# A change to a kernel

A Trainium2 kernel in raw Bass. Each change is traced through the code before it is run; then its result is given, and at the end why.

## The inputs

From the reference program:

~~~python
kernel_name = 'mk_adaln_d1_jaxref_r8_ce9e51'
~~~

The reference program's inputs, by name, type and shape:

~~~text
L0_attn_x: float32 [8, 512, 128]
L0_attn_W_in: float32 [256, 128]
L0_attn_W_state: float32 [128, 128]
L0_attn_W_dt: float32 [128, 128]
L0_attn_b_dt: float32 [128]
L0_attn_A_log: float32 [128]
L0_attn_W_C: float32 [128, 128]
L0_attn_D: float32 [128]
L0_attn_W_out: float32 [128, 128]
L0_ffn_Wq: float32 [128, 128]
L0_ffn_bq: float32 [128]
L0_ffn_Wk: float32 [128, 128]
L0_ffn_bk: float32 [128]
L0_ffn_Wv: float32 [128, 128]
L0_ffn_bv: float32 [128]
L0_ffn_Wo: float32 [128, 128]
L0_ffn_bo: float32 [128]
L0_ffn_Wg: float32 [128, 8]
L0_ffn_bg: float32 [8]
L0_ffn_W1: float32 [8, 128, 512]
L0_ffn_b1: float32 [8, 512]
L0_ffn_W2: float32 [8, 512, 128]
L0_ffn_b2: float32 [8, 128]
L0_ffn_g1: float32 [128]
L0_ffn_be1: float32 [128]
L0_ffn_g2: float32 [128]
L0_ffn_be2: float32 [128]
L0_c: float32 [8, 128]
L0_wmod: float32 [128, 768]
~~~

## The kernel

This version passes the check below. Parts that the changes do not touch are left out, as marked.

~~~python
import math
from contextlib import ExitStack
import concourse.bass as bass
from concourse import mybir
ALU = mybir.AluOpType
ACT = mybir.ActivationFunctionType
AX = mybir.AxisListType
F32 = mybir.dt.float32
BF16 = mybir.dt.bfloat16
I32 = mybir.dt.int32
P = 128
LN_EPS = 1e-5
# ... lines 13 to 17 left out
K = 2
G4 = 4
LEAD = 14
AHEAD = 5
BACKS = 4
# ... lines 23 to 28 stand in the diff
    def __init__(self, nc, start):
        self.nc, self.at = nc, start
    def place(self, name, shape, dtype=F32):
        size = 2 if dtype is BF16 else 4
        for n in shape[1:]:
            size *= n
        start = (self.at + 31) // 32 * 32
        self.at = start + size
        assert self.at <= self.nc.sbuf_usable_end, (name, self.at)
        return self.nc.alloc_sbuf_tensor_at(name, shape, dtype, offset=start)
def pieces_of(b, B):
    return ((0, 2), (2, 4)) if b == B - 1 else ((0, 4),)
def timetable(B, TB, tiles_of, groups):
    plan = []
# ... lines 43 to 49 left out
    for n in range(4):
        between.setdefault(2 + n, []).append(("regroup", n))
    for wave in range(B + len(first) + 1):
        plan += before_wave.get(wave, [])
        for k in reversed(range(len(first))):
            if 0 <= wave - k < B:
                plan.append((first[k], wave - k))
# ... lines 57 to 63 stand in the diff
    early = {(3, 6): [("h2_stats", 0, 0), ("h2_stats", 0, 1)],
             (4, 4): [("h2_norm", 0, 0), ("h2_norm", 0, 1)],
             (5, 3): [("h2_turn", 0)], (5, 4): [("h2_turn_out", 0)],
             (5, 6): [("rope", 0, 0, 0), ("rope", 0, 0, 1)],
             (6, 2): [("rope_out", 0, 0, 0), ("rope_out", 0, 0, 1)],
             (6, 4): [("rope", 0, 1, 0), ("rope", 0, 1, 1), ("hi", 0, 0), ("stack", 0, 0, 0), ("stack", 0, 0, 1), ("stack", 0, 0, 2)],
# ... lines 70 to 83 left out
    def at(tick, *stage):
        side.setdefault(max(tick, -LEAD), []).append(stage)
# ... lines 86 to 94 left out
    for b in range(1, B):
# ... lines 96 to 105 left out
        for n in range(2):
            at(r - 12 + 10 * n, "hi", b, n)
            for piece in range(3):
                at(r + 1 + 5 * n + piece, "stack", b, n, piece)
        at(r + 2, "v_mm", b)
# ... lines 111 to 116 stand in the diff
        at(r + 8, "ao_turn", b)
        at(r + 9, "ao_turn_out", b)
        at(r + 10, "ao_mm", b)
        at(r + 11, "ao_mm_out", b)
        for half in range(2):
# ... lines 122 to 134 left out
    nt = sum(tiles_of)
# ... lines 136 to 151 left out
    sides = [[stage for stage in rest if stage[0] not in ("ao_mm", "ao_mm_out", "x1_stats", "x1_norm", "x1_turn", "x1_turn_out", "g_mm", "route")],
             [("ao_mm", b), ("ao_mm_out", b), ("x1_stats", b, 0), ("x1_stats", b, 1)], [], [("x1_norm", b, 0), ("x1_norm", b, 1)], [],
             [("x1_turn", b), ("x1_turn_out", b)], [("g_mm", b), ("route", b, 0), ("route", b, 1), ("route", b, 2), ("route", b, 3)]]
    sides += [[("route", b, k) for k in range(k0, k0 + 6)] for k0 in range(4, 22, 6)]
    sides += [[("experts", 1)], [("sort", 1, 0)], [("sort", 1, k) for k in (1, 2, 3)], [("sort", 1, k) for k in (4, 5, 6)], [("sort", 1, 7)]]
# ... lines 157 to 177 stand in the diff
    TB = L // P
    NT = B * TB
    H = 16
    HD = D // H
    E, _, FF = a["W1"].shape
    NF = FF // P
    SCORE_SCALE = float(HD) ** -0.5
    GROUPS = ((0, B - 3), (B - 3, B))
    assert D == P and L == BANK and H == G4 * G4 and 3 * HD < 32
    tiles_of = [(K * L * (hi - lo) + E * (P - 1)) // P for lo, hi in GROUPS]
# ... lines 188 to 195 stand in the diff
    rates_at = plan.index(("rates", 0))
    turns, bank_of, uses, before_of, holder = {}, {}, [0] * 8, {}, {}
    for at, stage in enumerate(plan):
# ... lines 199 to 214 left out
        ring = rings.get(name)
# ... lines 216 to 228 left out
    with ExitStack() as scope:
        signals = {}
        def signal(name):
            if name not in signals:
                signals[name] = scope.enter_context(nc.semaphore(name))
            return signals[name]
# ... lines 235 to 237 left out
        def bank(*stage):
            return psum[:, bank_of[stage][0], :]
# ... lines 240 to 244 left out
        def bank_read(*stage):
            k, n = bank_of[stage]
            return read[k], n
        keep = Region(nc, nc.sbuf_base)
        X = keep.place("X", [P, NT, D])
# ... lines 250 to 262 left out
        Wqkv, cos_t, sin_t, before, Wg, b1c = (consts[:, sum(widths[:n]):sum(widths[:n + 1])] for n in range(len(widths)))
# ... lines 264 to 268 left out
        half = keep.place("half", [P, TB])
        rows8 = keep.place("rows8", [B, 6, D])
        ones = keep.place("ones", [P, P])
        tile_no = keep.place("tile_no_sb", [1, max(tiles_of)])
        hot = [keep.place(f"hot{k}", [P, E, NT]) for k in range(K)]
# ... lines 274 to 290 stand in the diff
        rest_at = keep.at
        ssm = Region(nc, rest_at)
        Wssm = ssm.place("Wssm", [P, 6, D])
        maxima_at = Region(nc, ssm.at - 4 * 4 * D)
# ... lines 295 to 324 left out
        mid = Region(nc, maxima_at.at)
# ... lines 326 to 335 left out
        NTG = max(h - l for l, h in GROUPS) * TB
# ... lines 337 to 341 left out
        picks = mid.place("picks", [P, NTG])
        compared = mid.place("compared", [1, max(tiles_of), E])
        tile_expert = mid.place("tile_expert", [1, max(tiles_of)])
        assert mid.at <= early_at
        tails = Region(nc, rope_at)
        xsT = [tails.place(f"xsT{i}", [P, P]) for i in range(2)]
        act_h = [tails.place(f"act_h{i}", [P, NF, P]) for i in range(2)]
# ... lines 349 to 356 stand in the diff
        assert end.at <= rest_at
        PAIRS = ((0, 0), (0, 1), (0, 2), (1, 0), (1, 1), (2, 0))
        HALF, MAXROW = P // 2, len(PAIRS) * HD
# ... lines 360 to 363 left out
        tiles = lambda t, b: t[:, b * TB:(b + 1) * TB, :]
        flat = lambda ap: ap.rearrange("p i d -> p (i d)")
# ... lines 366 to 370 left out
        def loads_of(j):
            return signal(f"sorted_x_in_{j % AHEAD}"), 16 * (j // AHEAD + 1)
# ... lines 373 to 386 stand in the diff
            in_turn = sorted(range(len(PAIRS)), key=lambda pair: PAIRS[pair][n])
            for at in in_turn[2 * piece:2 * piece + 2]:
                for u in range(2):
                    r0 = HALF * u + HD * at
                    yield (QS, KS)[n][b % 2][r0:r0 + HD, :, :], parts_of[n][HALF * u:HALF * (u + 1), PAIRS[at][n], :]
# ... lines 392 to 408 left out
        def sync_program(sp):
            numbers = {}
            sp.dma_start(first_pack[:, :], a["first_pack"]).then_inc(signal("first_in"), 16)
            sp.dma_start(tiles(X, 0), x_tiles[0]).then_inc(signal("x_in_0"), 16)
            sp.dma_start(Wssm[:, :, :], a["ssm_pack"].rearrange("c (n d) -> c n d", d=D)).then_inc(signal("ssm_in"), 16)
            sp.dma_start(vecs[:, :], a["vecs"]).then_inc(signal("ssm_in"), 16)
            sp.dma_start(row_pack[:, :], a["row_pack"].partition_broadcast(P)).then_inc(signal("ssm_in"), 16)
            sp.dma_start(Wqkv[:, W_O, :], a["consts"][:, W_O * D:(W_O + 1) * D]).then_inc(signal("ssm_in"), 16)
            for b in range(1, B):
                sp.dma_start(tiles(X, b), x_tiles[b]).then_inc(signal(f"x_in_{b}"), 16)
            sp.dma_start(consts[:, 0:W_O * D], a["consts"][:, 0:W_O * D]).then_inc(signal("qkv_in"), 16)
            angles = slice(6 * D, 6 * D + 2 * L)
            for u in range(2):
# ... lines 422 to 434 stand in the diff
                    sp.dma_start(KS[i][r0:r0 + 2, :, :], ones_b[0:HALF, :]).then_inc(signal(f"ones_row_in_{i}"), 16)
            def rates(_):
# ... lines 437 to 442 stand in the diff
                if b >= 2 and n == 0 and piece == 0:
                    sp.wait_ge(*bank_full("score", 64 * (b - 1) - 1))
                if b == 0 and n == 1 and piece < 2:
                    return
                sp.wait_ge(*part_made(b, n, piece))
                for dst, src in stack_parts(b, n, piece):
                    sp.dma_start(dst, src).then_inc(into, 16)
            def send_max(n):
                b, G = unit(n)
                sp.wait_ge(*bank_read("turn_max", n))
                for u in range(2):
                    r0, mine = HALF * u + MAXROW, slice(2 * TB * 2 * u, 2 * TB * 2 * (u + 1))
                    sp.dma_start(QS[b % 2][r0:r0 + 2, 2 * G:2 * G + 2, :], maxT[mine, n % 2, :]).then_inc(signal(f"max_in_{n % 4}"), 16)
            def moe_in(_):
                for e in range(E):
                    sp.dma_start(W2[:, e, :, :], a["W2"][e].rearrange("(f p) d -> p f d", p=P)).then_inc(signal("moe_weights_in"), 16)
                sp.dma_start(b2_rows[:, :, :], a["b2"].partition_broadcast(P)).then_inc(signal("moe_weights_in"), 16)
            def load(j):
                n, at = order[j]
                if at == 0:
# ... lines 463 to 469 stand in the diff
                    sp.wait_ge(signal("tiles_known"), n + 1)
                if j >= W1S:
# ... lines 472 to 491 stand in the diff
            def free(*stage):
                for k, n in before_of[stage]:
# ... lines 494 to 526 left out
            def gate_mm(b):
# ... lines 528 to 531 left out
                pe.matmul(bank("gate_mm", b), Wssm[:, W_GATE, :], hT[:, b, :], start=True, stop=True).then_inc(bank_full("gate_mm", b)[0], 1)
# ... lines 533 to 542 left out
            def attn(_):
                free("attn", 0)
                pe.wait_ge(signal("ssm_in"), 64)
                pe.matmul(bank("attn", 0)[0:B, 0:D], col("bv").to_broadcast([P, B]), Wqkv[:, W_O, :], start=True, stop=True).then_inc(bank_full("attn", 0)[0], 1)
            def dt_mm(b):
# ... lines 548 to 550 left out
                pe.matmul(bank("dt_mm", b), Wfused[:, 1, :], hT[:, b, :], start=True, stop=True).then_inc(bank_full("dt_mm", b)[0], 1)
            def decay(b):
                free("decay", b)
                pe.matmul(bank("decay", b), Wfused[:, 0, :], hT[:, b, :], start=True, stop=True).then_inc(bank_full("decay", b)[0], 1)
# ... lines 555 to 622 left out
            def ao_mm(b):
                free("ao_mm", b)
                pe.wait_ge(*bank_read("ao_turn", b))
                per_tile(lambda i: turned_x[:, i * P:(i + 1) * P], Wqkv[:, W_O, :], "ao_mm", b)
# ... lines 627 to 634 left out
            def sort(n, k):
                if k == 0:
                    nt = (GROUPS[n][1] - GROUPS[n][0]) * TB
# ... lines 638 to 641 left out
                    pe.matmul(bank("sort", n, 0)[:, E * nt:2 * E * nt], ones[:, :], flat_r, start=True, stop=True).then_inc(bank_full("sort", n, 0)[0], 1)
            def turn(j):
                free("turn", j)
                pe.wait_ge(*loads_of(j))
                pe.transpose(bank("turn", j)[:, 0:P], xs[j % AHEAD][:, :], ident[:, :]).then_inc(bank_full("turn", j)[0], 1)
# ... lines 647 to 654 left out
            def down(j):
                n, at = order[j]
                free("down", j)
                pe.wait_ge(*bank_read("up", j))
                if at == 0:
                    pe.wait_ge(signal("tiles_known"), n + 1)
                if j == 0:
                    pe.wait_ge(signal("moe_weights_in"), 16 * (E + 1))
                e = expert_number(numbers, mybir.EngineType.PE, j)
                for f in range(NF):
                    last = pe.matmul(bank("down", j)[:, 0:D], act_h[j % 2][:, f, :], W2[:, bass.ds(e, 1), f, :].rearrange("p o d -> p (o d)"),
                                     start=f == 0, stop=f == NF - 1)
                last.then_inc(bank_full("down", j)[0], 1)
            part = {"x_turn": x_turn, "gate_mm": gate_mm, "mods": mods, "rows8": modulation_rows, "ga_mm": ga_mm, "attn": attn, "rows_mm": rows_mm, "fuse": fuse, "dt_mm": dt_mm, "decay": decay,
# ... lines 669 to 674 left out
        def scalar_program(act):
# ... lines 676 to 679 left out
            def normed(dst, src, root, which):
                for i in which:
                    last = act.activation(dst[:, i, :], src[:, i, :], ACT.Identity, bias=root[:, 1, i:i + 1], scale=root[:, 0, i:i + 1])
                return last
            def x_norm(b):
# ... lines 685 to 688 left out
                normed(xn_a[:, s], tiles(X, b), rstd_a[:, s], range(2)).then_inc(signal("x_normed_1"), 1)
            def h2_norm(b, half):
                act.wait_ge(signal("h2_root_made"), b + 1)
                last = normed(tiles(X1, b), tiles(X, b), rstd_b[:, 0], range(2 * half, 2 * half + 2))
                if half:
                    last.then_inc(signal("h2_normed"), 1)
            def x1_norm(b, half):
                act.wait_ge(signal("x1_root_made"), b + 1)
                last = normed(tiles(X1, b), tiles(X1, b), rstd_b[:, 1], range(2 * half, 2 * half + 2))
# ... lines 698 to 708 stand in the diff
                act.wait_ge(*bank_full("x_turn", b))
                act.activation(hT[:, b, :], bank("x_turn", b), ACT.Identity, bias=modc[:, SA, b:b + 1], scale=modc[:, CA, b:b + 1]).then_inc(bank_read("x_turn", b)[0], 1)
# ... lines 711 to 713 left out
            def rates(_):
# ... lines 715 to 736 left out
            def stack(b, n, piece):
                if b == 0 and n == 1 and piece < 2:
                    act.wait_ge(*part_made(b, n, piece))
# ... lines 740 to 753 left out
            def mid(_):
# ... lines 755 to 790 left out
            part = {"x_turn": x_turn, "gate_mm": gate_mm, "rates": rates, "dt_mm": dt_mm, "dt_soft": dt_soft, "decay": decay, "stack": stack, "h2_turn_out": h2_turn,
# ... lines 792 to 796 left out
        def vector_program(dve):
            numbers, steps = {}, [0]
            step = signal("vector_step")
            def then(instruction):
                steps[0] += 1
                instruction.then_inc(step, 1)
            def held():
                dve.wait_ge(step, steps[0])
# ... lines 805 to 836 left out
            def gate_rows(_):
# ... lines 838 to 849 left out
                dve.scalar_tensor_tensor(out=rows8[:, GA:GB + 1, :], in0=sgn, scalar=-1.0, in1=size, op0=ALU.add, op1=ALU.mult).then_inc(signal("gates_made"), 1)
            def ga_mm(h):
                dve.wait_ge(*bank_full("ga_mm", h))
                dve.wait_ge(signal("ssm_in"), 64)
                dve.tensor_tensor(Wout_b[:, G4 * h:G4 * h + G4, :], bank("ga_mm", h).rearrange("p (j d) -> p j d", d=D), Wssm[:, W_OUT, :].unsqueeze(1).to_broadcast([P, G4, D]), ALU.mult).then_inc(bank_read("ga_mm", h)[0], 1)
# ... lines 855 to 864 left out
            def attn(_):
                dve.wait_ge(*bank_full("attn", 0))
                dve.wait_ge(signal("gates_made"), 1)
                dve.tensor_tensor(rows8[:, SB, :], rows8[:, SB, :], bank("attn", 0)[0:B, 0:D], ALU.add).then_inc(bank_read("attn", 0)[0], 1)
# ... lines 869 to 871 left out
                dve.tensor_tensor(rows8[:, GBE, :], rows8[:, GB, :], row("be2")[0:B, :], ALU.mult).then_inc(signal("rows8_made"), 1)
            def rates(_):
# ... lines 874 to 876 left out
                dve.tensor_scalar(negrate[:, :], rate3[:, 2:3], RATE_EPS, -1.0, ALU.add, ALU.mult).then_inc(signal("rates_made"), 1)
                dve.wait_ge(*bank_full("x_turn", B - 1))
            def decay(b):
# ... lines 880 to 882 left out
                dve.scalar_tensor_tensor(out=dt[:, :], in0=ed[:, :], scalar=-1.0, in1=bank("decay", b), op0=ALU.add, op1=ALU.mult).then_inc(bank_read("decay", b)[0], 1)
# ... lines 884 to 886 left out
            def scan(b):
                dt, ed = dts[b % SDEEP], eds[b % SDEEP]
                dve.wait_ge(*bank_read("decay", b))
                dve.tensor_tensor_scan(dt[:, :], ed[:, :], dt[:, :], 0.0, ALU.mult, ALU.subtract).then_inc(signal("scanned"), 1)
            def y_mm(b):
                dve.wait_ge(*bank_full("y_mm", b))
                dve.tensor_tensor(gate[:, b, :], bank("y_mm", b), gate[:, b, :], ALU.mult).then_inc(bank_read("y_mm", b)[0], 1)
            def o_mm(b):
                dve.wait_ge(*bank_full("o_mm", b))
                dve.tensor_tensor(flat(tiles(X, b)), flat(tiles(X, b)), bank("o_mm", b), ALU.add).then_inc(bank_read("o_mm", b)[0], 1)
# ... lines 897 to 904 left out
            def rope_half(b, n, j):
                dve.wait_ge(*bank_full("rope", b, n, j))
# ... lines 907 to 913 stand in the diff
            def hi(b, n):
                if b == 0:
# ... lines 916 to 919 left out
            def mid(_):
                dve.wait_ge(*bank_read("o_mm", B - 1))
            def maxima(t, part):
# ... lines 923 to 929 left out
                dve.tensor_reduce(whole[:, :, TB * h + q], pair("max", t, 0), AX.X, ALU.max, negate=True).then_inc(bank_read("max", t, 0)[0], 1)
# ... lines 931 to 941 left out
            def collect(n):
# ... lines 943 to 949 left out
                then(dve.reciprocal(rsum[:, :, :].unsqueeze(3), o[:, :, :, HD:HD + 1]))
                held()
                dst = ao[:, b % 2, :, :].rearrange("p i (j r d) -> p i j r d", j=G4, r=G4)[:, :, :, G, :]
                dve.tensor_tensor(dst, o[:, :, :, 0:HD], rsum[:, :, :].unsqueeze(3).to_broadcast([P, TB, G4, HD]), ALU.mult).then_inc(bank_read("collect", n)[0], 1)
            def ao_mm(b):
# ... lines 955 to 961 stand in the diff
                    summed(tiles(X1, b), stats_b[:, 1])
                else:
# ... lines 964 to 966 left out
            def route(b, k):
# ... lines 968 to 972 left out
                here = slice(b * TB, (b + 1) * TB)
                if k == 0:
                    dve.wait_ge(*bank_full("g_mm", b))
                    dve.tensor_tensor(lg[:, :, :], bank("g_mm", b)[:, 0:TB * E].rearrange("p (i e) -> p i e", e=E), erow(bg_row[:, :]), ALU.add).then_inc(bank_read("g_mm", b)[0], 1)
# ... lines 977 to 1019 left out
            def experts(n):
                t0, nt = GROUPS[n][0] * TB, (GROUPS[n][1] - GROUPS[n][0]) * TB
                run = running[:, 0:E * nt].rearrange("p (e i) -> p e i", e=E)
                held()
                dve.tensor_tensor(run, hot[0][:, :, t0:t0 + nt], hot[1][:, :, t0:t0 + nt], ALU.add).then_inc(signal("experts_summed"), 1)
            def sort(n, k):
                b0, b1 = GROUPS[n]
                t0, nt, nj = b0 * TB, (b1 - b0) * TB, tiles_of[n]
# ... lines 1028 to 1031 left out
                if k == 1:
                    dve.wait_ge(*bank_full("sort", n, 0))
                    dve.tensor_copy(flat_c, bank("sort", n, 0)[:, E * nt:2 * E * nt])
                    dve.tensor_copy(ranks[:, 0:E * nt], bank("sort", n, 0)[:, 0:E * nt]).then_inc(bank_read("sort", n, 0)[0], 1)
# ... lines 1036 to 1063 left out
                elif k == 5:
                    held()
                    then(dve.tensor_tensor(flat_r, flat_r, ranks[:, 0:E * nt], ALU.add))
                elif k == 6:
                    for c in range(K):
                        held()
                        then(dve.tensor_tensor(cnt, run, hot[c][:, :, t0:t0 + nt], ALU.mult))
# ... lines 1071 to 1076 stand in the diff
                    last.then_inc(signal("slots_known"), 1)
# ... lines 1078 to 1084 stand in the diff
                    held()
                    then(dve.tensor_scalar(tile_expert[:, 0:nj], tile_expert[:, 0:nj], float(E - 1), None, ALU.min))
                    held()
                    dve.tensor_copy(expert_of[n][:, :], tile_expert[:, 0:nj]).then_inc(signal("tiles_known"), 1)
            def turn(j):
                dve.wait_ge(*bank_full("turn", j))
# ... lines 1091 to 1096 stand in the diff
                    dve.wait_ge(signal("tiles_known"), n + 1)
                e = expert_number(numbers, mybir.EngineType.DVE, j)
                dve.wait_ge(*bank_full("down", j))
                if j == 0:
                    dve.wait_ge(signal("moe_weights_in"), 16 * (E + 1))
# ... lines 1102 to 1107 stand in the diff
                s, t0 = b % 2, b * TB
# ... lines 1109 to 1120 stand in the diff
                    else:
                        last.then_inc(signal("combined"), 1)
                        dve.wait_ge(signal("combined"), b + piece + 1)
                        for i in which:
                            last = dve.bn_stats(stats_c[:, s, i, :], X1[:, t0 + i, :])
                        then(last)
                        if b >= 2:
                            dve.wait_ge(signal("y_normed"), b - 1)
                        held()
# ... lines 1130 to 1138 stand in the diff
                    dve.tensor_tensor(fin[:, s, here, :], fin[:, s, here, :], tiles(X, b)[:, here, :], ALU.add).then_inc(signal("out_made"), 1)
            part = {"x_stats": x_stats, "x_norm_2": x_norm_2, "mods": mods, "gates": gate_rows, "ga_mm": ga_mm, "attn": attn, "rows_out": rows_mm, "fuse": fuse, "rates": rates,
# ... lines 1141 to 1147 stand in the diff
        def gpsimd_program(pool):
            def root(mv, into, made):
                pool.tensor_scalar(into[:, 0, :], mv[:, :, 1], LN_EPS, None, ALU.add)
                pool.tensor_scalar(into[:, 1, :], mv[:, :, 0], -1.0, 1.0, ALU.mult, ALU.mult).then_inc(signal("guard_added"), 1)
                roots[0] += 1
                pool.wait_ge(signal("guard_added"), roots[0])
                pool.tensor_tensor(into[:, 0, :], into[:, 0, :], half[:, 0:into.shape[-1]], ALU.pow).then_inc(signal("root_taken"), 1)
                pool.wait_ge(signal("root_taken"), roots[0])
                pool.tensor_tensor(into[:, 1, :], into[:, 1, :], into[:, 0, :], ALU.mult).then_inc(made, 1)
            roots = [0]
            pool.memset(half[:, :], -0.5).then_inc(signal("half_set"), 1)
# ... lines 1159 to 1172 left out
            def x1_stats(b, half_no):
                if half_no:
                    pool.wait_ge(signal("x1_summed"), b + 1)
                    if b:
# ... lines 1177 to 1183 stand in the diff
                        pool.wait_ge(signal("y_normed"), b - 1)
                    root(mv_c[:, b % 2, here], rstd_c[:, b % 2, :, here], signal("y_root_made"))
# ... lines 1186 to 1189 left out
            def rates(_):
                pool.wait_ge(*bank_full("x_turn", B - 1))
                value_ones(0)
            def skip(b):
                pool.wait_ge(*bank_read("y_mm", b))
                pool.wait_ge(signal("skip_scaled"), b + 1)
                pool.tensor_tensor(gate[:, b, :], gate[:, b, :], hT[:, b, :], ALU.add).then_inc(signal("skip_added"), 1)
            def skip_scale(b):
                pool.wait_ge(*bank_full("decay", b))
                pool.tensor_scalar(hT[:, b, :], hT[:, b, :], col("Dskip"), 1.0, ALU.mult, ALU.mult).then_inc(signal("skip_scaled"), 1)
            def h2_rows(b):
                hs = tiles(X1, b)
                pool.wait_ge(*bank_full("h2_turn", b))
                pool.wait_ge(*bank_read("rows_mm", b))
                pool.tensor_tensor(hs, hs, over_tiles(rows[:, b, CB, :]), ALU.mult).then_inc(signal("h2_scaled"), 1)
                pool.wait_ge(signal("h2_scaled"), b + 1)
                pool.tensor_tensor(hs, hs, over_tiles(rows[:, b, SB, :]), ALU.add).then_inc(signal("h2_made"), 1)
            def hi(b, n):
                pool.wait_ge(*bank_read("rope", b, n, 0))
                pool.wait_ge(*bank_read("rope", b, n, 1))
                pool.tensor_tensor(rope[0][:, :], rope[0][:, :], rope[1][:, :], ALU.add).then_inc(signal("rope_added"), 1)
                parts, made = parts_of[n], 3 * done("hi", b, n) - 2
                if b:
                    pool.wait_ge(signal("rope_added"), done("hi", b, n))
# ... lines 1214 to 1217 left out
                pool.wait_ge(signal("rest_made"), done("hi", b, n))
# ... lines 1219 to 1228 left out
            def mid(_):
                pool.wait_ge(*bank_read("o_mm", B - 1))
                value_ones(1)
            def x1_norm(b, half):
# ... lines 1233 to 1236 left out
                pool.tensor_tensor(x1, x1, over_tiles(row("g1")), ALU.mult).then_inc(signal("x1_scaled"), 1)
                pool.wait_ge(signal("x1_scaled"), b + 1)
                pool.tensor_tensor(x1, x1, over_tiles(row("be1")), ALU.add).then_inc(signal("x1_made"), 1)
            def scatter(n, t):
# ... lines 1241 to 1264 stand in the diff
        block = scope.enter_context(nc.Block())
        @block.sync
        def _(engine):
            sync_program(engine)
        @block.scalar
        def _(engine):
            scalar_program(engine)
        @block.vector
        def _(engine):
            vector_program(engine)
        @block.gpsimd
        def _(engine):
            gpsimd_program(engine)
        @block.tensor
        def _(engine):
            tensor_program(engine)
def _layout(inputs):
    import numpy as np
    g = {k: np.asarray(v) for k, v in inputs.items()}
    B, L, D = g["L0_attn_x"].shape
    E, _, FF = g["L0_ffn_W1"].shape
    H, HD = 16, D // 16
    order = np.array([(4 * gg + G) * HD + d for gg in range(4) for d in range(HD) for G in range(4)])
# ... lines 1288 to 1298 left out
    flat = lambda w: w.reshape(w.shape[0], -1)
# ... lines 1300 to 1310 left out
        "tile_no": np.arange(2 * B * L // D + E, dtype=np.float32)[None],
# ... lines 1312 to 1324 left out
~~~

## The check

Each version is built for the chip and then run in the instruction-level simulator with its race detector on. The run must end, and the outputs must be finite and agree with the reference within bounds. A version can fail by a data race, a semaphore race, a deadlock, NaN or inf, wrong values, a read of memory that it has not written, or a refusal by the build. The simulator fills memory that was never written with NaN and refuses most reads of bytes that still belong to an earlier tile.

## Change 1, to the kernel above

~~~diff
--- before.py
+++ after.py
@@ -23,6 +23,8 @@
 NUMBERS = 8
 DEEP = 4
 SDEEP = 3
+ROWS_OF = 8
+FINS = 4
 W1S = 6
 PTS = 8
 class Region:
@@ -57,7 +59,7 @@
         if 0 <= wave - 1 < B:
             plan.append(("x_norm_2", wave - 1))
         plan += between.get(wave, [])
-    plan.append(("rates", 0))
+    plan += [("rates", 0), ("places", 0)]
     def ssm_wave(w):
         stages = [("dt_mm", w), ("y_mm", w - 2), ("decay", w - 1), ("dt_soft", w), ("o_mm", w - 3), ("scan", w - 1)]
         return [(name, b) if 0 <= b < B else None for name, b in stages] + [None]
@@ -111,6 +113,7 @@
         at(r + 3, "v_out", b)
     for b in range(B):
         at(32 * (b - 1) + 6, "h2_rows", b)
+    at(40, "row_numbers", 0)
     hurried = {groups[0][1] - 1: 2, B - 2: 3}
     for b in range(B):
         r = 32 * b + 32
@@ -157,21 +160,24 @@
     sides += [[("scatter", 1, t)] for t in range(groups[1][0] * TB, groups[1][1] * TB)]
     sides += [[("shift", b)] for b in range(B)]
     last = groups[0][1]
-    back = [[("gather", b)] for b in range(groups[0][0], groups[0][0] + 2)] + 5 * [[]]
+    back = [[("fetch", b)] for b in range(groups[0][0], groups[0][0] + 2)] + 2 * [[]]
     for b in range(*groups[0]):
-        back += [[("combine", b, 0, 0)], [("combine", b, 1, 0)] + ([("gather", b + 2)] if b + 2 < last else []), [("combine", b, 2, 0)], [], [("combine", b, 3, 0)]]
+        back += [[("combine", b, 0, 0)], [("combine", b, 1, 0)] + ([("fetch", b + 2)] if b + 2 < last else [])]
+        back += [[("combine", b, k, 0)] for k in (2, 3, 4)]
     for j in range(32 * B + 2 - FIRST_TILE, nt + AHEAD + 2):
         plan += expert_step(j)
         plan += sides.pop(0) if sides else []
-        if j >= tiles_of[0] + AHEAD + 2:
+        if j >= tiles_of[0] + AHEAD + 4:
             plan += back.pop(0) if back else []
     for stages in sides + back:
         plan += stages
-    plan.append(("gather", groups[1][0]))
-    for b in range(*groups[1]):
-        if b + 1 < groups[1][1]:
-            plan.append(("gather", b + 1))
-        plan += [("combine", b, k, piece) for piece in range(len(pieces_of(b, B))) for k in range(4)]
+    plan += [("fetch", b) for b in range(*groups[1])]
+    pieces = [(b, piece) for b in range(*groups[1]) for piece in range(len(pieces_of(b, B)))]
+    for n, (b, piece) in enumerate(pieces):
+        plan += [("combine", b, k, piece) for k in range(4)]
+        if n:
+            plan.append(("combine", pieces[n - 1][0], 4, pieces[n - 1][1]))
+    plan.append(("combine", pieces[-1][0], 4, pieces[-1][1]))
     return plan
 def adaln_block(nc, a, out):
     B, L, D = a["x"].shape
@@ -188,8 +194,8 @@
     order = [(n, j) for n, t in enumerate(tiles_of) for j in range(t)]
     x_tiles = a["x"].rearrange("b (i p) d -> b p i d", p=P)
     out_tiles = out.rearrange("b (i p) d -> b p i d", p=P)
-    sorted_x = [nc.dram_tensor(f"sorted_x{n}", [t * P, D], F32).ap() for n, t in enumerate(tiles_of)]
-    sorted_y = [nc.dram_tensor(f"sorted_y{n}", [t * P, D], F32).ap() for n, t in enumerate(tiles_of)]
+    sorted_x = [nc.dram_tensor(f"sorted_x{n}", [t * P, D + 2], F32).ap() for n, t in enumerate(tiles_of)]
+    results = [nc.dram_tensor(f"results{n}", [P + K * L * (hi - lo), D], F32).ap() for n, (lo, hi) in enumerate(GROUPS)]
     plan = timetable(B, TB, tiles_of, GROUPS)
     late = plan.index(("late", 0))
     mid_at = plan.index(("mid", 0))
@@ -274,17 +280,24 @@
         share = [keep.place(f"share{k}", [P, NT]) for k in range(K)]
         slot_of = [keep.place(f"slot_of{k}", [P, NT], I32) for k in range(K)]
         expert_of = [keep.place(f"expert_of{n}", [1, t], I32) for n, t in enumerate(tiles_of)]
-        hT = Region(nc, keep.at).place("hT", [P, B, L])
-        X1 = keep.place("X1", [P, NT, D])
+        row_of = keep.place("row_of", [P, ROWS_OF], I32)
+        count_up = keep.place("count_up", [P, max(tiles_of)])
+        places = keep.place("places", [P, max(tiles_of)])
+        place_no = keep.place("place_no", [P, 1])
+        first_row = keep.place("first_row", [P, 1])
+        numbered = keep.place("numbered", [P, NT, D + 2])
+        hT = Region(nc, keep.at - 4 * L * B).place("hT", [P, B, L])
+        X1 = numbered[:, :, 1:D + 1]
         W1 = keep.place("W1_sb", [P, W1S, FF])
         Wqk = keep.place("Wqk", [P, 4, D])
         bias_qk = keep.place("bias_qk", [P, 4])
         ident_b = keep.place("ident_b", [P, P], BF16)
         ones_b = keep.place("ones_b", [P, P], BF16)
-        zeros = keep.place("zeros", [P, D])
+        zeros = keep.place("zeros", [P, D + 2])
         W2 = keep.place("W2_sb", [P, E, NF, D])
         b2_rows = keep.place("b2_rows", [P, E, D])
-        xs = [keep.place(f"xs{i}", [P, D]) for i in range(AHEAD)]
+        xs_rows = [keep.place(f"xs{i}", [P, D + 2]) for i in range(AHEAD)]
+        xs = [t[:, 1:D + 1] for t in xs_rows]
         late_at = keep.at
         KS = [keep.place(f"KS{i}", [P, H // 2, L], BF16) for i in range(2)]
         QS = [keep.place(f"QS{i}", [P, H // 2, L], BF16) for i in range(2)]
@@ -349,8 +362,8 @@
         ys = [tails.place(f"ys{i}", [P, D]) for i in range(4)]
         assert tails.at <= rope_end
         end = Region(nc, late_at)
-        back = [end.place(f"back{k}", [P, BACKS, TB, D]) for k in range(K)]
-        fin = end.place("fin", [P, 2, TB, D])
+        back = end.place("back", [P, BACKS, TB, K, D])
+        fin = end.place("fin", [P, FINS, TB, D])
         stats_c = end.place("stats_c", [P, 2, TB, 6])
         mv_c = end.place("mv_c", [P, 2, TB, 2])
         rstd_c = end.place("rstd_c", [P, 2, 2, TB])
@@ -373,14 +386,14 @@
         def weights_of(j):
             return signal(f"W1_in_{j % W1S}"), 16 * (j // W1S + 1)
         def stores_of(j):
-            return signal(f"sorted_y_out_{j % 4}"), 16 * (j // 4 + 1)
+            return signal(f"results_out_{j % 4}"), 16 * (j // 4 + 1)
         def stores_through(n):
             last = sum(tiles_of[:n + 1]) - 1
             return [stores_of(j) for j in range(last - 3, last + 1)]
-        def gathered(b, k, half):
-            return signal(f"gathered_{b % BACKS}_{k}_{half}"), 16 * TB // 2 * (b // BACKS + 1)
+        def fetched(b):
+            return signal(f"results_in_{b % BACKS}"), 16 * (b // BACKS + 1)
         def outs_of(b):
-            return signal(f"out_stored_{b % 2}"), 16 * (b // 2 + len(pieces_of(b, B)))
+            return signal(f"out_stored_{b % FINS}"), 16 * (b // FINS + len(pieces_of(b, B)))
         def values(n, kt):
             return bank_full("pv", n, 0) if kt == TB - 1 else (signal("values_added"), (TB - 1) * n + kt + 1)
         def stack_parts(b, n, piece):
@@ -422,13 +435,11 @@
                 sp.dma_start(consts[HALF * u:HALF * (u + 1), angles], a["consts"][0:G4 * HD:G4, angles].unsqueeze(1).to_broadcast([HD, 2 * G4, 2 * L])).then_inc(signal("consts_in"), 16)
             sp.dma_start(consts[:, 6 * D + 2 * L:], a["consts"][:, 6 * D + 2 * L:]).then_inc(signal("consts_in"), 16)
             sp.dma_start(tile_no[:, :], a["tile_no"][:, 0:max(tiles_of)]).then_inc(signal("consts_in"), 16)
+            sp.dma_start(count_up[:, :], a["tile_no"][0, 0:max(tiles_of)].partition_broadcast(P)).then_inc(signal("consts_in"), 16)
             for r in range(2 * G4):
                 for u in range(2):
                     first = HALF * u + 32 * (r % 2) + r // 2
                     sp.dma_start(bias_qk[HALF * u + r:HALF * (u + 1):2 * G4, :], a["vecs"][first:first + G4 * (HD - 1) + 1:G4, 3:7]).then_inc(signal("bias_in"), 16)
-            sp.wait_ge(signal("zeros_set"), 1)
-            for n, t in enumerate(tiles_of):
-                sp.dma_start(sorted_x[n].rearrange("(p r) d -> p r d", p=P), zeros[:, :].unsqueeze(1).to_broadcast([P, t, D])).then_inc(signal("zeroed"), 16)
             def set_ones(i):
                 for u in range(2):
                     r0 = HALF * u + MAXROW
@@ -437,6 +448,10 @@
                 sp.wait_ge(signal("ones_set"), 2)
                 set_ones(0)
                 set_ones(1)
+            def places_set(_):
+                sp.wait_ge(signal("zeros_set"), 2)
+                for n, t in enumerate(tiles_of):
+                    sp.dma_start(sorted_x[n].rearrange("(p r) d -> p r d", p=P), zeros[:, :].unsqueeze(1).to_broadcast([P, t, D + 2])).then_inc(signal("zeroed"), 16)
             def stack(b, n, piece):
                 s = b % 2
                 into = signal(f"{'qk'[n]}_stack_in_{s}")
@@ -463,7 +478,8 @@
                     sp.wait_ge(signal(f"scattered_{n}"), scatters[n])
                 if j >= AHEAD:
                     sp.wait_ge(*bank_full("turn", j - AHEAD))
-                sp.dma_start(xs[j % AHEAD][:, :], sorted_x[n][at * P:(at + 1) * P, :]).then_inc(loads_of(j)[0], 16)
+                    sp.wait_ge(signal("rows_known"), j - AHEAD + 1)
+                sp.dma_start(xs_rows[j % AHEAD][:, :], sorted_x[n][at * P:(at + 1) * P, :]).then_inc(loads_of(j)[0], 16)
             def weights(j):
                 n, at = order[j]
                 if at == 0:
@@ -472,20 +488,25 @@
                     sp.wait_ge(*bank_full("up", j - W1S))
                 e = expert_number(numbers, mybir.EngineType.SP, j)
                 sp.dma_start(W1[:, j % W1S, :], a["W1"][bass.ds(e, 1), :, :].rearrange("o d f -> d (o f)")).then_inc(weights_of(j)[0], 16)
-            def down(j):
-                n, at = order[j]
-                sp.wait_ge(*bank_read("down", j))
-                sp.dma_start(sorted_y[n][at * P:(at + 1) * P, :], ys[j % 4][:, :]).then_inc(stores_of(j)[0], 16)
+            def fetch(b):
+                n = 0 if b < GROUPS[0][1] else 1
+                if b == GROUPS[n][0]:
+                    for stored in stores_through(n):
+                        sp.wait_ge(*stored)
+                if b >= BACKS:
+                    sp.wait_ge(signal("combined"), b - BACKS + 1)
+                r0 = P + (b - GROUPS[n][0]) * K * L
+                sp.dma_start(back[:, b % BACKS].rearrange("p i c d -> p i (c d)"), results[n][r0:r0 + K * L, :].rearrange("(i p c) d -> p i (c d)", p=P, c=K)).then_inc(fetched(b)[0], 16)
             def combine(b, k, piece):
-                if k == 3:
+                if k == 4:
                     here = slice(*pieces_of(b, B)[piece])
                     sp.wait_ge(signal("out_made"), b + piece + 1)
-                    sp.dma_start(out_tiles[b][:, here, :], fin[:, b % 2, here, :]).then_inc(outs_of(b)[0], 16)
-            part = {"rates": rates, "stack": stack, "turn_max_out": send_max, "moe_in": moe_in, "load": load, "weights": weights, "down": down, "combine": combine}
+                    sp.dma_start(out_tiles[b][:, here, :], fin[:, b % FINS, here, :]).then_inc(outs_of(b)[0], 16)
+            part = {"rates": rates, "places": places_set, "stack": stack, "turn_max_out": send_max, "moe_in": moe_in, "load": load, "weights": weights, "fetch": fetch, "combine": combine}
             for name, *at in plan:
                 if name in part:
                     part[name](*at)
-            for b in range(B - 2, B):
+            for b in range(B - FINS, B):
                 sp.wait_ge(*outs_of(b))
         def tensor_program(pe):
             numbers = {}
@@ -698,11 +719,11 @@
                 if half:
                     last.then_inc(signal("x1_normed"), 1)
             def combine(b, k, piece):
-                if k == 2:
-                    if b >= 2:
-                        act.wait_ge(*outs_of(b - 2))
+                if k == 3:
+                    if b >= FINS:
+                        act.wait_ge(*outs_of(b - FINS))
                     act.wait_ge(signal("y_root_made"), b + piece + 1)
-                    normed(fin[:, b % 2], tiles(X1, b), rstd_c[:, b % 2], range(*pieces_of(b, B)[piece])).then_inc(signal("y_normed"), 1)
+                    normed(fin[:, b % FINS], tiles(X1, b), rstd_c[:, b % 2], range(*pieces_of(b, B)[piece])).then_inc(signal("y_normed"), 1)
             def x_turn(b):
                 if b == 0:
                     act.wait_ge(*bank_read("mods", 0))
@@ -907,7 +928,7 @@
                 if j == 0 and (b or n):
                     dve.wait_ge(signal("part_made"), 3 * done("hi", b, n) - 3)
                 if b == 0 and n == 0 and j == 0:
-                    dve.wait_ge(signal("consts_in"), 64)
+                    dve.wait_ge(signal("consts_in"), 80)
                     dve.wait_ge(signal("bias_in"), 256)
                 dve.scalar_tensor_tensor(out=rope[j][:, :], in0=bank("rope", b, n, j), scalar=bias_qk[:, 2 * n + j:2 * n + j + 1], in1=(cos_t, sin_t)[j][:, :],
                                          op0=ALU.add, op1=ALU.mult).then_inc(bank_read("rope", b, n, j)[0], 1)
@@ -955,7 +976,7 @@
                 hs = tiles(X1, b)
                 dve.wait_ge(*bank_full("ao_mm", b))
                 dve.wait_ge(signal("h2_made"), b + 1)
-                dve.tensor_tensor(flat(hs), flat(hs), bank("ao_mm", b), ALU.add).then_inc(bank_read("ao_mm", b)[0], 1)
+                dve.tensor_tensor(hs, hs, bank("ao_mm", b).rearrange("p (i d) -> p i d", d=D), ALU.add).then_inc(bank_read("ao_mm", b)[0], 1)
             def x1_stats(b, half):
                 if half == 0:
                     dve.wait_ge(*bank_read("ao_mm", b))
@@ -1071,6 +1092,8 @@
                         held()
                         then(dve.tensor_reduce(picks[:, 0:nt], cnt.rearrange("p e i -> p i e"), AX.X, ALU.add))
                         held()
+                        if c == K - 1:
+                            dve.tensor_copy(numbered[:, t0:t0 + nt, D + 1], picks[:, 0:nt])
                         last = dve.tensor_copy(slot_of[c][:, t0:t0 + nt], picks[:, 0:nt])
                         if c < K - 1:
                             then(last)
@@ -1078,7 +1101,7 @@
                 elif k == 7:
                     cmp = compared[:, 0:nj, :]
                     if n == 0:
-                        dve.wait_ge(signal("consts_in"), 64)
+                        dve.wait_ge(signal("consts_in"), 80)
                     then(dve.tensor_tensor(cmp, tile_no[:, 0:nj].unsqueeze(2).to_broadcast([1, nj, E]), ends[0:1, :].unsqueeze(1).to_broadcast([1, nj, E]), ALU.is_ge))
                     held()
                     then(dve.tensor_reduce(tile_expert[:, 0:nj], cmp, AX.X, ALU.add))
@@ -1091,6 +1114,11 @@
                 if j >= 2:
                     dve.wait_ge(*bank_full("up", j - 2))
                 dve.tensor_copy(xsT[j % 2][:, :], bank("turn", j)[:, 0:P]).then_inc(bank_read("turn", j)[0], 1)
+                dve.wait_ge(*loads_of(j))
+                if j >= ROWS_OF:
+                    dve.wait_ge(*stores_of(j - ROWS_OF))
+                dve.scalar_tensor_tensor(out=row_of[:, j % ROWS_OF:j % ROWS_OF + 1], in0=xs_rows[j % AHEAD][:, D + 1:D + 2], scalar=places[:, order[j][1]:order[j][1] + 1], in1=xs_rows[j % AHEAD][:, 0:1],
+                                         op0=ALU.is_equal, op1=ALU.add).then_inc(signal("rows_known"), 1)
             def down(j):
                 n, at = order[j]
                 if at == 0:
@@ -1102,6 +1130,20 @@
                 if j >= 4:
                     dve.wait_ge(*stores_of(j - 4))
                 dve.tensor_tensor(ys[j % 4][:, :], bank("down", j)[:, 0:D], b2_rows[:, bass.ds(e, 1), :].rearrange("p o d -> p (o d)"), ALU.add).then_inc(bank_read("down", j)[0], 1)
+            def places_set(_):
+                dve.wait_ge(signal("consts_in"), 80)
+                then(dve.tensor_reduce(first_row[:, :], before[:, :], AX.X, ALU.add))
+                held()
+                then(dve.tensor_scalar(place_no[:, :], first_row[:, :], -1.0, float(P - 1), ALU.mult, ALU.add))
+                held()
+                dve.tensor_scalar(places[:, :], count_up[:, :], float(P), place_no[:, 0:1], ALU.mult, ALU.add)
+                then(dve.tensor_scalar(first_row[:, :], place_no[:, :], float(K), float(P), ALU.mult, ALU.add))
+                dve.wait_ge(signal("zeros_set"), 1)
+                dve.tensor_copy(zeros[:, 0:1], place_no[:, :]).then_inc(signal("zeros_set"), 1)
+            def row_numbers(_):
+                for lo, hi in GROUPS:
+                    last = dve.tensor_scalar(numbered[:, lo * TB:hi * TB, 0], count_up[:, 0:(hi - lo) * TB], float(K * P), first_row[:, 0:1], ALU.mult, ALU.add)
+                last.then_inc(signal("tokens_numbered"), 1)
             def shift(b):
                 dve.tensor_tensor(tiles(X, b), tiles(X, b), over_tiles(rows[:, b, GBE, :]), ALU.add).then_inc(signal("residual_shifted"), 1)
             def combine(b, k, piece):
@@ -1109,12 +1151,11 @@
                 which = range(*pieces_of(b, B)[piece])
                 here = slice(*pieces_of(b, B)[piece])
                 if k < 2:
-                    for half in sorted({i // 2 for i in which}):
-                        dve.wait_ge(*gathered(b, k, half))
+                    dve.wait_ge(*fetched(b))
                     if k:
                         held()
                     for i in which:
-                        last = dve.scalar_tensor_tensor(out=X1[:, t0 + i, :], in0=back[k][:, b % BACKS, i, :], scalar=share[k][:, t0 + i:t0 + i + 1], in1=X1[:, t0 + i, :],
+                        last = dve.scalar_tensor_tensor(out=X1[:, t0 + i, :], in0=back[:, b % BACKS, i, k, :], scalar=share[k][:, t0 + i:t0 + i + 1], in1=X1[:, t0 + i, :],
                                                         op0=ALU.mult, op1=ALU.add)
                     if k == 0:
                         then(last)
@@ -1130,9 +1171,9 @@
                         for i in which:
                             last = dve.bn_aggr(mv_c[:, s, i, :], stats_c[:, s, i, :])
                         last.then_inc(signal("y_summed"), 1)
-                elif k == 3:
+                elif k == 4:
                     dve.wait_ge(signal("y_normed"), b + piece + 1)
-                    n = here.stop - here.start
+                    n, s = here.stop - here.start, b % FINS
                     then(dve.tensor_tensor(fin[:, s, here, :], fin[:, s, here, :], rows[:, b, GG, :].unsqueeze(1).to_broadcast([P, n, D]), ALU.mult))
                     held()
                     dve.wait_ge(signal("residual_shifted"), b + 1)
@@ -1141,7 +1182,7 @@
                     "decay": decay, "dt_soft": dt_soft, "scan": scan, "y_mm": y_mm, "o_mm": o_mm, "h2_stats": h2_stats,
                     "rope_out": rope_half, "hi": hi, "mid": mid, "max": maxima, "turn_max_out": turn_max, "collect_out": collect, "ao_mm_out": ao_mm,
                     "x1_stats": x1_stats, "route": route, "experts": experts, "sort": sort, "turn": turn, "down": down,
-                    "shift": shift, "combine": combine}
+                    "places": places_set, "row_numbers": row_numbers, "shift": shift, "combine": combine}
             for name, *at in plan:
                 if name in part:
                     part[name](*at)
@@ -1177,7 +1218,7 @@
                         pool.wait_ge(signal("x1_normed"), b)
                     root(mv_b[:, 1], rstd_b[:, 1], signal("x1_root_made"))
             def combine(b, k, piece):
-                if k == 1:
+                if k == 2:
                     here = slice(*pieces_of(b, B)[piece])
                     pool.wait_ge(signal("y_summed"), b + piece + 1)
                     if b >= 2:
@@ -1241,24 +1282,20 @@
                 if t == GROUPS[n][0] * TB:
                     pool.wait_ge(signal("slots_known"), n + 1)
                     pool.wait_ge(signal("x1_made"), GROUPS[n][1])
+                    pool.wait_ge(signal("tokens_numbered"), 1)
                     if n == 0:
                         pool.wait_ge(signal("zeroed"), 32)
                 for c in range(K):
                     pool.indirect_dma_start(sorted_x[n], bass.IndirectOffsetOnAxis(ap=slot_of[c][:, t:t + 1], axis=0),
-                                            X1[:, t, :], None).then_inc(signal(f"scattered_{n}"), 16)
-            def gather(b):
-                n = 0 if b < GROUPS[0][1] else 1
-                if b == GROUPS[n][0]:
-                    for stored in stores_through(n):
-                        pool.wait_ge(*stored)
-                if b >= BACKS:
-                    pool.wait_ge(signal("combined"), b - BACKS + 1)
-                for i in range(TB):
-                    for c in range(K):
-                        pool.indirect_dma_start(back[c][:, b % BACKS, i, :], None, sorted_y[n],
-                                                bass.IndirectOffsetOnAxis(ap=slot_of[c][:, b * TB + i:b * TB + i + 1], axis=0)).then_inc(gathered(b, c, i // 2)[0], 16)
+                                            numbered[:, t, :], None).then_inc(signal(f"scattered_{n}"), 16)
+            def down(j):
+                n, at = order[j]
+                pool.wait_ge(signal("rows_known"), j + 1)
+                pool.wait_ge(*bank_read("down", j))
+                pool.indirect_dma_start(results[n], bass.IndirectOffsetOnAxis(ap=row_of[:, j % ROWS_OF:j % ROWS_OF + 1], axis=0),
+                                        ys[j % 4][:, :], None).then_inc(stores_of(j)[0], 16)
             part = {"rates": rates, "y_mm": skip, "decay": skip_scale, "x_stats": x_stats, "h2_stats": h2_stats, "x1_stats": x1_stats, "combine": combine, "h2_rows": h2_rows, "hi": hi, "regroup": regroup,
-                    "mid": mid, "x1_norm": x1_norm, "scatter": scatter, "gather": gather}
+                    "mid": mid, "x1_norm": x1_norm, "scatter": scatter, "down": down}
             for name, *at in plan:
                 if name in part:
                     part[name](*at)
~~~

### Trace

1. The hunks in order.
 - Constants: `ROWS_OF = 8`, `FINS = 4`.
 - Plan: a `places` stage after `rates`, `row_numbers` at tick 40, `fetch` for `gather`, and `combine` with k 0 to 4, the last delayed by one piece in the tail.
 - DRAM: `sorted_x` rows widen to D + 2; `results` replaces `sorted_y`, with P spare rows in front.
 - SBUF: `row_of`, `count_up`, `places`, `place_no`, `first_row` and `numbered`. `hT` aliases the end of `numbered`, X1 is its columns 1 to D, `xs` is a view, `back` is one tensor and `fin` has four slots.
 - Semaphores: `results_out_*`, `results_in_*`, `rows_known`, `tokens_numbered`; `out_stored_*` modulo 4; `zeros_set` reaches 2; `consts_in` reaches 80.
 - SP: zero fill moved, `load` waits also for `rows_known`, `down` removed, `fetch` added.
 - ACT and DVE: combine renumbered, `ao_mm` add in 3-D, the row number computed in `turn`, new `places_set` and `row_numbers`.
 - Pool: `gather` removed, an indirect store in `down` added, wider scatter.

2. Shapes. L = 512, D = 128, TB = 4. With B = 8 and E = 8 as working values, the groups are (0,5) and (5,8), and `tiles_of` is [47, 31], total 78.

3. Does `hT` stay inside `numbered`? One batch of `numbered` is 4·130·4 = 2080 bytes, a multiple of 32, so `keep.at - 4 * L * B` is aligned and `hT` ends exactly where `numbered` ends. `hT[b]` begins at 32·B + 2048b and `numbered` batch b at 2080b. Batch b therefore touches only `hT[b-1]` and `hT[b]`, and batch 0 only `hT[0]`. `h2_norm(b)` follows the root of batch b, which follows `o_mm(b)` and so the scan work on batches b and b-1. `row_numbers`, at tick 40, comes after DVE's `mid` wait on `o_mm` of B-1. The alias only looks backward, so it closes.

4. Space. `fin` grows by 4096 bytes: `back` is 16384 and `fin` 8192, with the statistics after them, inside the 32768 bytes of KS plus QS. `keep` grows by roughly 1 KiB; its total cannot be formed from the printed lines.

5. Row arithmetic. `before` is read as strictly triangular (k before m); its contents are left out. Its row sum is then 127 - p, so `place_no` is p. `places[p, t]` is 128t + p, the slot number, and `first_row` becomes 2p + 128. For tile i of a group, column 0 is 128 + 256i + 2p. In `turn`, `is_equal` adds 1 where this slot is the token's second slot. The result is 128 + 2(128i + p) + c, which is what `"(i p c) d -> p i (c d)"` from `r0 = P + ...` reads. A padding row carries column 0 = its filling partition (0 to 127) and last column 0, so it goes to a spare row, also when slot 0 is padding (0 + 1).

6. DVE hazards in `places_set`. `first_row` is read after `held()`, and `place_no` is held before its readers. `places` has no increment of its own, but the next op has, and DVE is strict FIFO; many `held()` calls precede `turn(0)`. `zeros[:, 0:1]` is written after `zeros_set` 1, and SP waits for 2 before the fill. The memset itself is left out.

7. `consts_in`: two DMAs in the loop, the tail, `tile_no` and `count_up` make 5·16 = 80. Both printed waits are raised. Whether an unprinted wait uses 64 cannot be seen.

8. Who writes all 130 columns before scatter? Columns 1 to 128 are under `x1_made`, column 0 under `tokens_numbered`, and column 129 is copied just before the `slot_of` copy that raises `slots_known`, in DVE order. Closed.

9. Load slots. `xs_rows[j % 5]` is rewritten after `bank_full("turn", j-5)` and `rows_known` ≥ j-4, which is the read of tile j-5. For j = 5 this is 1. The DVE wait `loads_of(j)` cannot be met by load j+5, because that load waits for `rows_known` j+1.

10. `row_of` slots. At j = 8 DVE waits `stores_of(0)`, 16 on `results_out_0`. At j = 77 it waits `stores_of(69)`, 16·18 on slot 1. `ys[j % 4]` waits `stores_of(j-4)`, so increments on one semaphore never overlap. Pool waits `rows_known` j+1 and the DVE result of `down(j)`. The index is int32 and the source is SBUF, legal for GpSimd.

11. Can two stores write the same spare row while both are in flight? The fill gives partition p's value to rows 47p to 47p+46. Row 5760 starts tile 45 and lies in p = 122 (5734 to 5780), so tiles 44 and 45, if both are all padding, share spare row 122, with nothing ordering the two stores. The Trainium skill's DMA page says a repeated scatter index keeps one writer's data, and that DMAs are ordered only by completion semaphores. No `fetch` reads rows below P, so no value is harmed. Whether the detector reports this data-dependent overlap of two indirect writes on the Pool queue is not decided by the printed lines. It remains a real risk of B.

12. `fetch`. It waits for the last four stores of the group, and each stands for its whole modulo-4 chain. Down lags the step by at most 7, so `down(46)` is planned by step 53, while the first `fetch` is at 56 or later. The back list has 4 + 25 = 29 entries for steps 56 to 84, an exact fit. `fetch(4)` needs `combined` 1 and `fetch(7)` needs 4; group 0 gives 5. `fetched(7)` is 32 on slot 3, one DMA for batch 3 and one for 7.

13. Does `fetch` overwrite live KS? It follows store 46, hence PE's `down(46)`. The side list, which scatters group 1 before its tile 47 loads, puts 27 entries from the start of that second loop through the last scatter, so the loop starts by step 20 at the latest and PE's attention work is earlier in its queue. Closed.

14. `fin` and the outputs. ACT for b = 4 waits `outs_of(0)` = 16. Batch 7 totals 16 for batch 3 plus 32 for its two pieces, 48 = 16·(1 + 2). SP's last waits cover 4 to 7. The delayed k = 4 keeps `out_made` in piece order. `residual_shifted`: `shift(b)` comes by step 47 + b at the latest, and `combine(b, 4)` at 64 + 5b, so DVE does not wait on itself.

15. Deadlock. Each new wait names a stage earlier in the plan or one that needs nothing later from the waiter: SP's `load(j)` waits for `turn(j-5)`, which needs load j-5, up j-7 and store j-13. No cycle is found.

16. Weighing. No certain fault appears. The riskiest new access is the indirect store to `results`: its real rows are unique, and `stores_through` orders them before `fetch`. The spare-row overlap of step 11 is the main doubt, then an unseen `consts_in` wait. The forecast is a pass.

Verdict before the run: it passes the check (chance of passing: 73 in 100).

### Result

The version failed with a data race.

~~~text
RaceCondition: Single-core race (core 0)
WRITE(results0) without proper synchronization with prior op WRITE(results0) that updates results_out_3 to 176, but this WRITE only waited on results_out_3 >= 160. Both are SDMA packets (numbered per (queue, engine) ring, over the whole run, in the order their producers registered them): prior is packets on SWDGE queue 0 (qPoolDynamic) engines 8,9,10,11,12,13,14,15 (#107 on engine 0); current is packet #108 on SWDGE queue 0 (qPoolDynamic) engine 1: one is a single packet on engine 1 and the other is sprayed over several engines, of which that one is not known to move, alone, the bytes both tou [cut]
Prior Instruction I-10526 :  PL DMACopy out=[dt.float32@results0_set:[[128, 5248], [1, 128]]] in=[dt.float32@ys3_154_set:[[128, 128], [1, 128]], dt.int32@row_of_69_set+3:[[8, 128], [1, 1]], R[Pool_last_index_10524]] queue=qPoolDynamic mode=Copy oob_is_err=True cce_op=AluOpType.bypass single_packet=False ant_dge_precooked=False  update:S[results_out_3]+=16
Current Instruction I-10531 :  PL DMACopy out=[dt.float32@results0_set:[[128, 5248], [1, 128]]] in=[dt.float32@ys0_151_set:[[128, 128], [1, 128]], dt.int32@row_of_69_set+4:[[8, 128], [1, 1]], R[Pool_last_index_10529]] queue=qPoolDynamic mode=Copy oob_is_err=True cce_op=AluOpType.bypass single_packet=False ant_dge_precooked=False  update:S[results_out_0]+=16
~~~

## Trying a fix

Step 11 found this. 176 on `results_out_3` is store 43; the current write is store 44; both hit spare row 119, which fills rows 5593 to 5639 across boundary 5632. The message is cut. Spare rows must be unique per tile; mending the fill keeps stores overlapped.

~~~diff
--- before.py
+++ after.py
@@ -452,5 +452,5 @@
                 sp.wait_ge(signal("zeros_set"), 2)
                 for n, t in enumerate(tiles_of):
-                    sp.dma_start(sorted_x[n].rearrange("(p r) d -> p r d", p=P), zeros[:, :].unsqueeze(1).to_broadcast([P, t, D + 2])).then_inc(signal("zeroed"), 16)
+                    sp.dma_start(sorted_x[n].rearrange("(p r) d -> p r d", r=HALF), zeros[0:2 * t, :].unsqueeze(1).to_broadcast([2 * t, HALF, D + 2])).then_inc(signal("zeroed"), 16)
             def stack(b, n, piece):
                 s = b % 2
~~~

Partition p now fills rows 64p to 64p + 63, so tile t owns spare rows 2t and 2t + 1 in both groups; a padded slot 0 uses row 1, still tile 0's. With 47 and 31 tiles the fill needs 94 and 62 partitions, within 128. `zeroed` still reaches 32. Repeated spare rows inside one store remain, as before. A later fault in `fetch` or `combine`, hidden so far, is the main risk; a pass is likely. Chance of passing: 80 in 100.

The patched version passed the check.

The run confirms the fill as the place; the patched version was not run on a chip. The message prints no row number: row 119 is computed from the printed fill with 47 tiles, which takes E = 8 as in step 2, and with `place_no` equal to p, which rests on the left-out contents of `before` as step 5 reads them. The patch cures the fault: no two tiles share a spare row. It adds no wait, so stores still overlap; the fill now uses 94 and 62 partitions instead of 128. "Spare rows must be unique per tile" is too strong: a completion wait between neighbouring stores would also order the writes. The old line crossed tile boundaries in both groups; the printed lines show no other place with the slip.

## Why change 1 failed

The rule comes from the check: two DMA writes to the same bytes need an order between them, such as a completion wait; that both are issued from Pool gives none. Before the change SP stored tile `at` to `sorted_y[n][at * P:(at + 1) * P, :]`, so no two stores touched the same row and none had to wait for its neighbour.

On a chip no value suffers: `fetch` starts at `r0 = P + ...`, so spare rows are never read. The DMA page's rule that one duplicate's write lands concerns only discarded data here.

The trace in hindsight. Step 11 found the mechanism, then left it open: "Whether the detector reports this data-dependent overlap ... is not decided by the printed lines". The check itself fails two DMA writes to the same memory that nothing orders, and the same step had stated that only completion semaphores order DMAs. That nobody reads the bytes is no exception to that rule. `stores_of` uses modulo 4, so it gives neighbouring stores no order.

The step also tried only tiles 44 and 45. Group 0 holds 5120 real rows in 47 tiles, 6016 slots, so 896 slots must be padding. If each expert is padded to whole tiles, as `tiles_of` suggests (the lines that rank the rows are left out), its padding ends where its successor's real rows begin, so the first place to look is the last expert's padding and the empty tiles after it, searched by tile boundary; a successor with only a few real rows can share a spare row across a boundary as well; the pair 43 and 44 comes before the one tried.

Step 16 then ranked this as a doubt and forecast a pass. The arithmetic of steps 5, 9 and 10 holds.

To carry over. When a scatter sends padding to dummy rows, check that two stores in flight never share a dummy row. This race detector reports the overlap even if nobody reads those rows.
